# A change to a kernel

A Trainium2 kernel in raw Bass. Each change is traced through the code before it is run; then its result is given, and at the end why.

## The inputs

From the reference program:

~~~python
kernel_name = 'mk_decoder_preln_d1_seqx_r4_9a8624'
~~~

The reference program's inputs, by name, type and shape:

~~~text
x: float32 [8, 512, 256]
ctx_1024: float32 [8, 64, 256]
itok_BxS_8_8191: int32 [8, 512]
itok_BxS2_1_8191: int32 [8, 64]
mask_BxSxS2_if1: int32 [8, 512, 64]
L0_attn_Wq: float32 [256, 256]
L0_attn_Wk: float32 [256, 256]
L0_attn_Wv: float32 [256, 256]
L0_attn_Wf: float32 [256, 256]
L0_attn_g_norm_w: float32 [64]
L0_attn_Wo: float32 [256, 256]
L0_xattn_W_q: float32 [256, 256]
L0_xattn_W_k: float32 [256, 256]
L0_xattn_W_v: float32 [256, 256]
L0_xattn_W_o: float32 [256, 256]
L0_ffn_Wr: float32 [256, 8]
L0_ffn_W1: float32 [8, 256, 1024]
L0_ffn_W3: float32 [8, 256, 1024]
L0_ffn_W2: float32 [8, 1024, 256]
~~~

## The kernel

This version passes the check below. Parts that the changes do not touch are left out, as marked.

~~~python
from contextlib import ExitStack
import concourse.bass as bass
import numpy as np
from concourse import mybir
ALU = mybir.AluOpType
ACT = mybir.ActivationFunctionType
AX = mybir.AxisListType
F32 = mybir.dt.float32
I32 = mybir.dt.int32
U32 = mybir.dt.uint32
F32R = mybir.dt.float32r
BF16 = mybir.dt.bfloat16
P = 128
B, T, D = 8, 512, 256
NCH = B * T // P
CPB = T // P
KT = D // P
H, M = 4, 64
# ... lines 19 to 21 left out
XH, XD, KL = 16, 16, 64
HPT = P // XD
PAIRS = XH // 2
VW = 2 * XD + 2
XSCALE = 1.0 / 4.0
HIDDEN = 1.0e38
E, F, TOPK = 8, 1024, 2
CAP = -(-B * T * TOPK * 5 // (4 * E))
SLOTS = E * CAP
GS = 256
# ... lines 32 to 38 left out
PARTS = 3
ONES_AT = KL
PLACES_AT = KL + PARTS
# ... lines 42 to 48 left out
def decoder_layer(nc, x, qpos, kpos, mask, ctx_t, wq, wk, wv, wf, gnorm, wo,
                  xwq_t, xwk_t, xwv_t, xwo_t, wr, w1, w3, w2, out):
    key_dram = nc.dram_tensor("key_biases", (3, B * XH, KL), BF16, kind="Internal").ap()
    query_dram = nc.dram_tensor("query_places", (NCH, PARTS * PARTS, P), BF16, kind="Internal").ap()
    xe_dram = nc.dram_tensor("expert_rows", (SLOTS, ROW), F32, kind="Internal").ap()
    ctx = ExitStack()
    with ctx:
        def sb(name, shape, dt=F32):
            return ctx.enter_context(nc.sbuf_tensor(name, shape, dt))
        def sem(name):
            return ctx.enter_context(nc.semaphore(name))
        ident = sb("ident", [P, P])
        half = sb("half", [P, P])
        neg_half = sb("neg_half", [P, 4])
        idle_v, idle_g = sb("idle_v", [P, 1]), sb("idle_g", [P, 3])
        before_experts = ExitStack()
        def setup(name, shape, dt=F32):
            return before_experts.enter_context(nc.sbuf_tensor(name, shape, dt))
        slope_of, slope = setup("slope_of", [P, B, XH]), setup("slope", [P, 1])
        kp_i = setup("kp_i", [P, KL], I32)
        kp, kp_top, kb = setup("kp", [P, KL]), setup("kp_top", [P, 1]), setup("kb", [P, PARTS, KL])
        kb_part = setup("kb_part", [P, PARTS, KL], BF16)
        sl, sl_part = setup("sl", [P, PARTS, XH]), setup("sl_part", [P, PARTS, XH], BF16)
        sl_wide = setup("sl_wide", [P, PARTS, XH, KL], BF16)
        qp_i, qp = setup("qp_i", [P, NCH], I32), setup("qp", [P, NCH])
        qp_row = setup("qp_row", [P, PARTS, P])
        qp_part = setup("qp_part", [P, PARTS, P], BF16)
# ... lines 76 to 80 left out
        def part1(name, shape, dt=F32):
            return tiles1.enter_context(nc.sbuf_tensor(name, shape, dt))
        causal = part1("causal", [P, P])
        tri_half = part1("tri_half", [P, P])
        ones = part1("ones", [P, P])
        before = part1("before", [P, P], BF16)
# ... lines 87 to 89 left out
        pair_of = part1("pair_of", [P, 2])
        slopes = part1("slopes", [P, XH])
        expert_no = part1("expert_no", [P, E])
        w_in = part1("w_in", [P, KT, 4 * D])
        wo_raw = part1("wo_raw", [P, KT, D])
        gn = part1("gn", [P, 1])
        wo_s = part1("wo_s", [P, KT, D])
        xw = part1("xw", [P, 4, KT, D])
        wr_s = part1("wr_s", [P, KT, E])
        ctx_s = part1("ctx_s", [P, KT, B * KL])
        ctx2 = raw[0][:, :, :].rearrange("p k (b i n) -> p k b i n", b=B, i=2)
        key_rows = part1("key_rows", [P, XH, KL], BF16)
# ... lines 102 to 104 left out
        k_all = part1("k_all", [P, KT, B * KL])
        v_all = part1("v_all", [P, B, PAIRS, VW])
        xin = part1("xin", [P, 4, D])
        f_st, f_mv, f_var, f_rstd = (part1(t, [P, w]) for t, w in (("f_st", 6), ("f_mv", 2), ("f_var", 1), ("f_rstd", 1)))
# ... lines 109 to 151 left out
        both = part1("both", [P, E], BF16)
        taken = part1("taken", [P, E])
# ... lines 154 to 156 left out
        base = part1("base", [P, 2])
# ... lines 158 to 170 left out
        banks = ctx.enter_context(nc.psum_tensor("banks", [P, 8 * 512], F32))
        bank = [banks[:, i * 512:(i + 1) * 512] for i in range(8)]
        turns = [
# ... lines 174 to 176 left out
            [("vf", 0), ("ks_cols", 0), ("logits", 0), ("r_cols", 3)],
            [("o_cols", 1), ("values", 2), ("sums", 0)],
            [("x_scores0", 2), ("p_cols", 0)],
            [("x_scores1", 2), ("gates", 0), ("y", 1), ("e_cols1", 2), ("xq", 1)],
# ... lines 181 to 189 stand in the diff
            sem("parts_stored"), sem("sl_landed"), sem("key_rows_landed"), sem("places_landed"))
        small_made, ctx_doubled, ctx_mm, v_made = sem("small_made"), sem("ctx_doubled"), sem("ctx_mm"), sem("v_made")
        k_made = sem("k_made")
        x_landed = [sem(f"x_landed{i}") for i in range(4)]
        mask_landed = [sem(f"mask_landed{i}") for i in range(2)]
        def sems(names):
            return [sem(t) for t in names.split()]
        f_stats, f_vared, f_rstded, f_normed, f_cols_mm, f_cols_ok, qk_mm, vf_mm = sems(
# ... lines 198 to 202 left out
        logits_mm, lg_ok, lgm_ok, lgd_ok, be_ok, bsum_ok, brec_ok, bp_ok, p_mm, p_ok, mix_mm, mix_ok = sems(
            "logits_mm lg_ok lgm_ok lgd_ok be_ok bsum_ok brec_ok bp_ok p_mm p_ok mix_mm mix_ok")
# ... lines 205 to 231 left out
                def run(lag, work):
                    n = b * CPB + c - lag
                    if not isinstance(n, int) or 0 <= n < NCH:
                        work(n, (c - lag) % CPB, b + (c - lag) // CPB)
# ... lines 236 to 265 left out
        def splits(d, j, f):
            e, g = 2 * d + j // GPE, j % GPE
            if g in (1, 2, 3) and f in (3, 6) and not is_last(e, E - 1):
                return e + 1, (g - 1) * 2 + (f == 6)
            return None
        def later(n, k):
# ... lines 272 to 279 stand in the diff
        @block.sync
        def _(sp):
            def feat(w):
# ... lines 283 to 294 stand in the diff
            sp.dma_start(gn[M:2 * M, :], gcol).then_inc(w_landed, 16)
            for j, w in ((0, xwq_t), (3, xwo_t)):
                sp.dma_start(xw[:, j, :, :], feat(w)).then_inc(w_landed, 16)
            sp.dma_start(wr_s[:, :, :], feat(wr)).then_inc(w_landed, 16)
            sp.dma_start(qp_i[:, :], qpos).then_inc(w_landed, 16)
            for b in range(B):
                sp.dma_start(kp_i[b * XH:(b + 1) * XH, :], kpos[b:b + 1, :].to_broadcast([XH, KL])).then_inc(w_landed, 16)
# ... lines 302 to 313 left out
            def load_key_rows(b):
                if later(b, 1):
                    sp.wait_ge(xs_mm, b * CPB)
                sp.dma_start(key_rows[ONES_AT:ONES_AT + PARTS, :, :], key_dram[:, bass.ds(b * XH, XH), :])\
                  .then_inc(key_rows_landed, 16)
            def load_places(n):
                if later(n, 1):
# ... lines 321 to 339 stand in the diff
            def step(b, c, x_on=True):
# ... lines 341 to 351 left out
                if c == 1 and later(b, 1):
                    load_key_rows(b)
                if later(s, X2_LAG):
# ... lines 355 to 360 stand in the diff
            sp.wait_ge(sl_landed, 16 * PARTS)
            load_expert(0)
            with sp.Fori(2, B - 1) as b:
                for c in range(CPB):
# ... lines 365 to 389 left out
        def _(pool):
            pool.memset(empty[:, :], 0.0).then_inc(consts_made, 1)
            pool.wait_ge(consts_made, 1)
            pool.iota(empty[:, D:D + 1], [[0, 1]], base=SPARE, channel_multiplier=1,
# ... lines 394 to 422 stand in the diff
            pool.affine_select(out=slope_of[:, :, :],
                               in_=slopes[:, :].rearrange("p (b h) -> p b h", b=1).to_broadcast([P, B, XH]),
                               compare_op=ALU.is_equal, fill=0.0, base=0, pattern=[[-XH, B], [-1, XH]],
# ... lines 426 to 432 stand in the diff
            pool.wait_ge(consts_step, CONSTS)
            for j in range(PARTS):
                if j == 0:
                    pool.tensor_scalar(sl[:, 0, :], slopes[:, :], -1.0, None, ALU.mult).then_inc(sl_step, 1)
                else:
                    pool.tensor_tensor(sl[:, j, :], sl[:, j - 1, :], sl_part[:, j - 1, :], ALU.subtract).then_inc(sl_step, 1)
                pool.wait_ge(sl_step, 3 * j + 1)
                pool.tensor_copy(sl_part[:, j, :], sl[:, j, :]).then_inc(sl_step, 1)
# ... lines 441 to 455 stand in the diff
                power(n, r_var, r_rstd, r_vared, r_rstded, r_normed)
            def head_power(n, c, b):
                power(n, b_ms, b_rms, ms_ok, rms_ok, bw_ok)
# ... lines 459 to 487 left out
            def send_rows(n, c, b):
# ... lines 489 to 492 left out
                hold(0)
                for k in range(2):
                    pool.indirect_dma_start(
# ... lines 496 to 503 stand in the diff
                run(1, keys)
# ... lines 505 to 511 left out
            def add_rows(g, par):
                pool.wait_ge(y_ok, g + 1)
                for a in range(2):
# ... lines 515 to 518 left out
                    pool.indirect_dma_start(
                        out=out, out_offset=bass.IndirectOffsetOnAxis(ap=token[par][a][:, :], axis=0),
                        in_=y_s[:, par, a, :], in_offset=None, compute_op=ALU.add).then_inc(added, 16)
# ... lines 522 to 524 left out
            pool.wait_ge(added, NG * 32)
# ... lines 526 to 531 stand in the diff
                act.wait_ge(ready, n + 1)
                act.activation(dst, src, ACT.Copy, scale=amount).then_inc(done, 1)
# ... lines 534 to 538 left out
                evacuate(n, x_xnt[:, :, :], two(tile["x_cols"][:, 0:D]), x_cols_mm, xq_mm, x_cols_ok)
# ... lines 540 to 543 left out
                act.activation(query_rows[0:KL, :], tile["x_cols"][0:KL, D:D + P], ACT.Copy).then_inc(query_rows_ok, 1)
# ... lines 545 to 552 left out
            def ks_columns(n, c, b):
# ... lines 554 to 557 left out
                act.activation(s_t[:, :, :], two(tile["ks_cols"][:, D:2 * D]), ACT.Copy).then_inc(ks_ok, 1)
            def e_columns(n, c, b):
# ... lines 560 to 562 left out
                for k in range(2):
# ... lines 564 to 569 stand in the diff
                act.wait_ge(vf_mm, n + 1)
# ... lines 571 to 573 left out
                act.activation(v_s[:, c % 2, :], tile["vf"][:, 0:D], ACT.Copy).then_inc(v_ok, 1)
# ... lines 575 to 616 left out
                act.activation(b_sq[:, :, :], tile["read"][:, 0:D].rearrange("p (h m) -> p h m", h=H), ACT.Square)\
# ... lines 618 to 628 left out
            def step(run):
# ... lines 630 to 635 left out
                run(0, gates)
# ... lines 637 to 642 stand in the diff
                run(3, r_columns)
# ... lines 644 to 687 left out
        def _(dve):
            dve.memset(tile["sums"], 0.0)
            for t in (*hk, *hv):
# ... lines 691 to 742 stand in the diff
                hold()
# ... lines 744 to 747 left out
                dve.tensor_scalar(var[:, :], mv[:, 1:2], EPS, None, ALU.add).then_inc(vared_s, 1)
            def norm(n, src, dst, mv, rstd, rstded_s, normed_s):
                dve.wait_ge(rstded_s, n + 1)
                dve.tensor_scalar(dst, src, mv[:, 0:1], rstd[:, 0:1], ALU.subtract, ALU.mult).then_inc(normed_s, 1)
            def wide(t, n):
                return t.rearrange("p (h a) -> p h a", a=1).to_broadcast([P, t.shape[1], n])
            def heads(t):
                return t.rearrange("p (h m) -> p h m", h=H)
# ... lines 756 to 761 stand in the diff
            def f_norm(n, c, b):
                if later(n, 1):
                    dve.wait_ge(f_cols_mm, n)
                norm(n, xin[:, c, :], f_xn[:, :], f_mv, f_rstd, f_rstded, f_normed)
# ... lines 766 to 789 left out
            def start_states(n, c, b):
                if later(n, 1):
                    dve.wait_ge(z_ok, n)
                if later(n, 2):
                    dve.wait_ge(read_mm, n - 1)
                dve.wait_ge(decay_mm, n + 1)
                if c == 0:
                    dve.memset(hk[c % 2][:, :, :], 0.0)
                    dve.memset(hv[c % 2][:, :, :], 0.0).then_inc(h_ok, 1)
                else:
                    for i in range(2):
                        own = (slice(M * i, M * i + M), slice(0, 2), slice(M * i, M * i + M))
                        dve.tensor_tensor(hk[c % 2][own], zk[own], two(decay[:, :])[own], ALU.mult)
                        last = dve.tensor_tensor(
                            hv[c % 2][own], zv[own],
                            two(tile["decay_cols"][:, 0:D])[M * i:M * i + M, :, 0:1].to_broadcast([M, 2, M]), ALU.mult)
                    last.then_inc(h_ok, 1)
# ... lines 807 to 811 left out
            def causal_scores(n, c, b):
                if later(n, 1):
                    dve.wait_ge(logits_mm, n)
                dve.wait_ge(scores_mm, n + 1)
                dve.tensor_tensor(a_s[:, :, :].rearrange("p (m i) t -> p i m t", i=2), two_banks, causal_h, ALU.mult)\
                   .then_inc(a_ok, 1)
# ... lines 818 to 820 left out
                dve.tensor_tensor(lg[:, :, :], heads(tile["logits"][:, 0:D]), heads(up[:, c % 2, :]), ALU.mult).then_inc(lg_ok, 1)
# ... lines 822 to 833 left out
            def softmax_sum(n, c, b):
                dve.wait_ge(be_ok, n + 1)
                dve.tensor_reduce(b_sum[:, :], b_e[:, :, :], AX.X, ALU.add).then_inc(bsum_ok, 1)
                dve.wait_ge(bsum_ok, n + 1)
                dve.reciprocal(b_rec[:, :], b_sum[:, :]).then_inc(brec_ok, 1)
            def causal_mix(n, c, b):
                if later(n, 1):
                    dve.wait_ge(read_mm, n)
                dve.wait_ge(mix_mm, n + 1)
                dve.tensor_tensor(bt_s[:, :, :].rearrange("p (m i) t -> p i m t", i=2), two_banks, causal_h, ALU.mult)\
                   .then_inc(mix_ok, 1)
# ... lines 845 to 864 left out
                dve.tensor_tensor(b_o[:, :, :], heads(tile["read"][:, 0:D]), wide(b_w[:, :], M), ALU.mult)\
# ... lines 866 to 887 left out
                                  tile["values"][:, 0:PAIRS * VW].rearrange("p (j n) -> p j n", n=VW)[:, :, 2 * XD:VW],
# ... lines 889 to 897 left out
                    tile["values"][:, 0:PAIRS * VW].rearrange("p (j n) -> p j n", n=VW)[:, :, 0:2 * XD]
# ... lines 899 to 905 left out
                dve.tensor_tensor(x2[:, c % 2, :], tile["xy"][:, 0:D], x1[:, c % 2, :], ALU.add).then_inc(x2_ok, 1)
# ... lines 907 to 943 left out
            def places(n, c, b):
# ... lines 945 to 963 left out
                dve.tensor_tensor(slot_f[:, :], pos[:, :], base[:, :], ALU.add).then_inc(route_step, 1)
                dve.wait_ge(route_step, n * ROUTE_STEPS + 9)
                dve.tensor_copy(r_xn[:, c % 2, 0, D + 1:ROW], r_p[:, :])
# ... lines 967 to 975 stand in the diff
                run(2, x_maximum)
# ... lines 977 to 981 left out
                run(4, places)
# ... lines 983 to 989 stand in the diff
                run(0, causal_scores)
                run(1, x_norm)
# ... lines 992 to 1001 stand in the diff
                hi, lo = w_s[par][m]
                dve.tensor_tensor(lo[:, i, :], raw[m][:, i, :], hi[:, i, :], ALU.subtract).then_inc(w_lo_ok, 1)
# ... lines 1004 to 1065 left out
        def _(pe):
            def flip(dst, tiles, done):
                for i, t in enumerate(tiles):
                    last = pe.transpose(dst[0:t.shape[1], i * P:(i + 1) * P], t, ident[:, :])
                last.then_inc(done, 1)
            def product(dst, pairs):
                for i, (lhs, rhs) in enumerate(pairs):
                    last = pe.matmul(dst, lhs, rhs, start=(i == 0), stop=(i == len(pairs) - 1))
# ... lines 1074 to 1106 stand in the diff
                            [(w_in[:, k, m * P:(m + 1) * P], f_xnt[:, k, :]) for k in range(KT)])
                product(tile["qk"][:, D:2 * D], [(f_xnt[:, k, :], w_in[:, k, D:2 * D]) for k in range(KT)])\
                    .then_inc(qk_mm, 1)
# ... lines 1110 to 1119 left out
            def ks_columns(n, c, b):
                pe.wait_ge(s_ok, n + 1)
                pe.wait_ge(qk_ok, n + 1)
                bank_left(pe, "ks_cols", n)
                flip(tile["ks_cols"], halves(k_s[:, c % 2, :]) + halves(s_s[:, c % 2, :]), ks_mm)
            def sum_states(n, c, b):
                pe.wait_ge(v_ok, n + 1)
                bank_left(pe, "sums", n)
                for a, (keys, rows) in enumerate(((k_s, s_s), (s_s, v_s))):
                    for h in range(H):
                        i, cols = h % 2, slice(h * M, (h + 1) * M)
                        last = product(tile["sums"][M * i:M * i + M, a * D + h * M:a * D + (h + 1) * M],
                                       [(keys[:, c % 2, cols], rows[:, c % 2, cols])])
                last.then_inc(sums_mm, 1)
            def by_pair(names, keys, queries):
                for m in range(PAIRS1):
                    for i in range(2):
                        rows = slice(M * i, M * i + M)
                        last = product(tile[names[i]][:, m * P:(m + 1) * P], [(keys[rows, m, :], queries[rows, m, :])])
                return last
            def scores(n, c, b):
                pe.wait_ge(kt_ok, n + 1)
                for name in ("scores0", "scores1"):
                    bank_left(pe, name, n)
                by_pair(("scores0", "scores1"), k_t, q_t[:, c % 2, :, :]).then_inc(scores_mm, 1)
            def with_states(dst, queries, states, weights, rows, weights_ok, n):
                for m in range(PAIRS1):
# ... lines 1147 to 1149 left out
                    for h in (2 * m, 2 * m + 1):
                        cols = slice(h * M, (h + 1) * M)
                        last = pe.matmul(dst[:, cols], weights[:, h, :], rows[:, cols], start=False, stop=(h % 2 == 1))
                return last
            def logits(n, c, b):
                pe.wait_ge(h_ok, n + 1)
                bank_left(pe, "logits", n)
                last = with_states(tile["logits"], q_t[:, c % 2, :, :], hk[c % 2], a_s, s_s[:, c % 2, :], a_ok, n)
                last.then_inc(logits_mm, 1)
            def p_columns(n, c, b):
                pe.wait_ge(bp_ok, n + 1)
                bank_left(pe, "p_cols", n)
                flip(tile["p_cols"], halves(b_p), p_mm)
            def mix(n, c, b):
                pe.wait_ge(p_ok, n + 1)
                for name in ("mix0", "mix1"):
                    bank_left(pe, name, n)
                by_pair(("mix0", "mix1"), s_t, p_t).then_inc(mix_mm, 1)
            def read_out(n, c, b):
                pe.wait_ge(p_ok, n + 1)
                bank_left(pe, "read", n)
                last = with_states(tile["read"], p_t, hv[c % 2], bt_s, v_s[:, c % 2, :], mix_ok, n)
                last.then_inc(read_mm, 1)
            def o_columns(n, c, b):
                pe.wait_ge(bo_ok, n + 1)
                bank_left(pe, "o_cols", n)
# ... lines 1176 to 1186 stand in the diff
                pe.wait_ge(x_cols_ok, n + 1)
                bank_left(pe, "xq", n)
                for m in range(2):
                    last = product(tile["xq"][:, m * P:(m + 1) * P],
                                   [(xw[:, 0, k, m * P:(m + 1) * P], x_xnt[:, k, :]) for k in range(KT)])
                last.then_inc(xq_mm, 1)
# ... lines 1193 to 1225 left out
                    last = product(tile["values"][:, j * VW:(j + 1) * VW], [(e_t[:, j, :], v_bd[:, j, :])])
# ... lines 1227 to 1234 left out
                product(tile["xy"][:, 0:D], [(xo_t[:, k, :], xw[:, 3, k, :]) for k in range(KT)]).then_inc(xy_mm, 1)
# ... lines 1236 to 1239 left out
            def r_logits(n, c, b):
                pe.wait_ge(r_cols_ok, n + 1)
                bank_left(pe, "r_logits", n)
                product(tile["r_logits"][:, 0:E], [(r_xnt[:, k, :], wr_s[:, k, :]) for k in range(KT)]).then_inc(rlg_mm, 1)
            def counts(n, c, b):
                pe.wait_ge(both_ok, n + 1)
# ... lines 1246 to 1258 stand in the diff
                run(3, x_project_o)
# ... lines 1260 to 1268 stand in the diff
                run(0, p_columns)
# ... lines 1270 to 1276 stand in the diff
                if later(g, 1):
                    pe.wait_ge(xet_ok, g)
                flip(bank[0], [xe[:, par, a, k * P:(k + 1) * P] for k in range(KT) for a in range(2)], xet_mm)
# ... lines 1280 to 1339 left out
~~~

## The check

Each version is built for the chip and then run in the instruction-level simulator with its race detector on. The run must end, and the outputs must be finite and agree with the reference within bounds. A version can fail by a data race, a semaphore race, a deadlock, NaN or inf, wrong values, a read of memory that it has not written, or a refusal by the build. The simulator fills memory that was never written with NaN and refuses most reads of bytes that still belong to an earlier tile. The race detector takes semaphore waits and drains, with what follows from them, as order. Queue order serves between TensorE's matmuls and transposes, except in the row-tile case below; on another engine it does not order a compute instruction's write after an earlier compute instruction's read, whatever the distance. It also counts as data races, when nothing orders them, two engines on one PSUM bank and 32-partition quadrant, reads included; two matmuls from different row tiles of one tiling mode into one bank and quadrant; and two Pool instructions in which different Q7 cores both read or both write the same 16 partitions, the cores being counted from each operand's start partition. A wait on an engine's compute instruction covers its earlier compute instructions. Most reads of SBUF or PSUM bytes last written under another tensor's name are refused, padding included.

## Change 1, to the kernel above

~~~diff
--- before.py
+++ after.py
@@ -181,9 +181,12 @@
             [("r_logits", 4), ("xy", 3), ("x_cols", 1)],
         ]
         tile = {t: bank[i][:, :] for i, turn in enumerate(turns) for t, _ in turn}
+        KEYS_AT = ("x_cols", "read")
+        VALUES_AT = ("values", "p_cols", "x_cols", "read")
         x_scores_all = banks[:, 5 * 512:7 * 512].rearrange("p (h k) -> p h k", h=XH)
         two_banks = banks[:, 512:3 * 512].rearrange("p (i c) -> p i c", i=2)[:, :, 0:D].rearrange("p i (m t) -> p i m t", m=2)
         consts_made, w_landed, ctx_landed, zeros_sent = sem("consts_made"), sem("w_landed"), sem("ctx_landed"), sem("zeros_sent")
+        vf_landed, qk_landed, chunk_consts = sem("vf_landed"), sem("qk_landed"), sem("chunk_consts")
         consts_step = sem("consts_step")
         kb_step, sl_step, qp_step, qp_mm = sem("kb_step"), sem("sl_step"), sem("qp_step"), sem("qp_mm")
         parts_stored, sl_landed, key_rows_landed, places_landed = (
@@ -272,8 +275,9 @@
             return not isinstance(n, int) or n >= k
         def is_last(n, last):
             return isinstance(n, int) and n == last
-        CONSTS = 20 + XH
-        W_LOADS = 11 + B
+        CONSTS = 11 + XH
+        W_LOADS = 7 + B
+        CHUNK_CONSTS = 9
         x_rows = x.rearrange("b (c p) d -> (b c p) d", p=P)
         mask_rows = mask.rearrange("b t k -> (b t) k")
         block = ctx.enter_context(nc.Block())
@@ -283,12 +287,12 @@
                 return w.rearrange("(k p) n -> p k n", p=P)
             def load_x(n, c):
                 sp.dma_start(xin[:, c, :], x_rows[bass.ds(n * P, P), :]).then_inc(x_landed[c], 16)
+            load_x(0, 0)
+            for j, w, landed in ((2, wv, vf_landed), (3, wf, vf_landed), (0, wq, qk_landed), (1, wk, qk_landed)):
+                sp.dma_start(w_in[:, :, j * D:(j + 1) * D], feat(w)).then_inc(landed, 16)
             sp.dma_start(ctx_s[:, :, :], feat(ctx_t)).then_inc(ctx_landed, 16)
             for j, w in ((1, xwk_t), (2, xwv_t)):
                 sp.dma_start(xw[:, j, :, :], feat(w)).then_inc(ctx_landed, 16)
-            load_x(0, 0)
-            for j, w in enumerate((wq, wk, wv, wf)):
-                sp.dma_start(w_in[:, :, j * D:(j + 1) * D], feat(w)).then_inc(w_landed, 16)
             sp.dma_start(wo_raw[:, :, :], feat(wo)).then_inc(w_landed, 16)
             gcol = gnorm.rearrange("(m a) -> m a", a=1)
             sp.dma_start(gn[0:M, :], gcol).then_inc(w_landed, 16)
@@ -321,19 +325,20 @@
                     sp.wait_ge(xs_mm, n)
                 sp.dma_start(query_rows[PLACES_AT:BIAS_ROWS, :], query_dram[bass.ds(n, 1), :, :].rearrange("a r t -> (a r) t"))\
                   .then_inc(places_landed, 16)
-            sp.wait_ge(consts_step, CONSTS)
-            for j in range(PARTS):
-                sp.wait_ge(sl_step, 3 * j + 3)
-                rows = slice(PLACES_AT + j * PARTS, PLACES_AT + (j + 1) * PARTS)
-                sp.dma_start(key_rows[rows, :, :], sl_wide[0:PARTS, j, :, :]).then_inc(sl_landed, 16)
-            sp.wait_ge(kb_step, 9)
-            sp.dma_start(key_dram.rearrange("i p k -> p i k"), kb_part[:, :, :]).then_inc(parts_stored, 16)
-            sp.wait_ge(qp_step, 7)
-            for j in range(PARTS):
-                sp.dma_start(query_dram[:, j * PARTS:(j + 1) * PARTS, :], qp_part[0:NCH, :, :]).then_inc(parts_stored, 16)
-            sp.wait_ge(parts_stored, 64)
-            load_key_rows(0)
-            load_places(0)
+            def key_biases():
+                sp.wait_ge(consts_step, CONSTS)
+                for j in range(PARTS):
+                    sp.wait_ge(sl_step, 3 * j + 3)
+                    rows = slice(PLACES_AT + j * PARTS, PLACES_AT + (j + 1) * PARTS)
+                    sp.dma_start(key_rows[rows, :, :], sl_wide[0:PARTS, j, :, :]).then_inc(sl_landed, 16)
+                sp.wait_ge(kb_step, 9)
+                sp.dma_start(key_dram.rearrange("i p k -> p i k"), kb_part[:, :, :]).then_inc(parts_stored, 16)
+                sp.wait_ge(qp_step, 7)
+                for j in range(PARTS):
+                    sp.dma_start(query_dram[:, j * PARTS:(j + 1) * PARTS, :], qp_part[0:NCH, :, :]).then_inc(parts_stored, 16)
+                sp.wait_ge(parts_stored, 64)
+                load_key_rows(0)
+                load_places(0)
             def store_x2(n, par):
                 sp.wait_ge(x2_ok, n + 1)
                 sp.dma_start(out[bass.ds(n * P, P), :], x2[:, par, :]).then_inc(x2_stored[par], 16)
@@ -355,6 +360,8 @@
                     store_x2(s - X2_LAG, (c - X2_LAG) % 2)
             for c in range(2 * CPB):
                 step(c // CPB, c % CPB)
+                if c == 0:
+                    key_biases()
                 if c < 4:
                     empty_rows(c)
             sp.wait_ge(ctx_mm, 1 + B)
@@ -394,29 +401,41 @@
                       allow_small_or_imprecise_dtypes=True).then_inc(consts_made, 1)
             pool.iota(token_no[:, :], [[P, NCH]], base=0, channel_multiplier=1,
                       allow_small_or_imprecise_dtypes=True).then_inc(consts_made, 1)
-            pool.memset(ident[:, :], 0.0).then_inc(consts_step, 1)
-            pool.memset(ones[:, :], 1.0).then_inc(consts_step, 1)
+            def hold(i):
+                return pool.tensor_tensor(idle_g[:, i:i + 1], half[:, 0:1], half[:, 0:1], ALU.add)
+            def power(n, var, rstd, ready, done, used):
+                if later(n, 1):
+                    pool.wait_ge(used, n)
+                pool.wait_ge(ready, n + 1)
+                pool.tensor_tensor(rstd[:, :], var[:, :], neg_half[:, 0:var.shape[1]], ALU.pow).then_inc(done, 1)
+            def f_power(n, c, b):
+                power(n, f_var, f_rstd, f_vared, f_rstded, f_normed)
+            pool.memset(ident[:, :], 0.0).then_inc(chunk_consts, 1)
+            pool.memset(ones[:, :], 1.0).then_inc(chunk_consts, 1)
+            pool.memset(half[:, :], 0.5).then_inc(chunk_consts, 1)
+            pool.memset(neg_half[:, :], -0.5).then_inc(chunk_consts, 1)
+            pool.memset(taken[:, :], 0.0).then_inc(chunk_consts, 1)
+            pool.iota(expert_no[:, :], [[1, E]], base=0, channel_multiplier=0,
+                      allow_small_or_imprecise_dtypes=True).then_inc(chunk_consts, 1)
+            pool.wait_ge(chunk_consts, 3)
+            pool.affine_select(out=ident[:, :], in_=ident[:, :], compare_op=ALU.not_equal, fill=1.0,
+                               base=0, pattern=[[-1, P]], channel_multiplier=1).then_inc(chunk_consts, 1)
+            pool.affine_select(out=tri_half[:, :], in_=half[:, :], compare_op=ALU.is_ge, fill=-0.5,
+                               base=0, pattern=[[1, P]], channel_multiplier=-1).then_inc(chunk_consts, 1)
+            pool.affine_select(out=causal[:, :], in_=ones[:, :], compare_op=ALU.is_ge, fill=0.0,
+                               base=0, pattern=[[1, P]], channel_multiplier=-1).then_inc(chunk_consts, 1)
+            pool.wait_ge(chunk_consts, CHUNK_CONSTS)
+            f_power(0, 0, 0)
             pool.memset(all_b[:, :], 1.0).then_inc(consts_step, 1)
-            pool.memset(half[:, :], 0.5).then_inc(consts_step, 1)
-            pool.memset(neg_half[:, :], -0.5).then_inc(consts_step, 1)
-            pool.memset(taken[:, :], 0.0).then_inc(consts_step, 1)
             for h in range(XH):
                 pool.memset(slopes[:, h:h + 1], SLOPE[h]).then_inc(consts_step, 1)
-            pool.iota(expert_no[:, :], [[1, E]], base=0, channel_multiplier=0,
-                      allow_small_or_imprecise_dtypes=True).then_inc(consts_step, 1)
-            pool.wait_ge(consts_step, 7 + XH)
-            pool.affine_select(out=ident[:, :], in_=ident[:, :], compare_op=ALU.not_equal, fill=1.0,
-                               base=0, pattern=[[-1, P]], channel_multiplier=1).then_inc(consts_step, 1)
-            pool.affine_select(out=causal[:, :], in_=ones[:, :], compare_op=ALU.is_ge, fill=0.0,
-                               base=0, pattern=[[1, P]], channel_multiplier=-1).then_inc(consts_step, 1)
-            pool.affine_select(out=tri_half[:, :], in_=half[:, :], compare_op=ALU.is_ge, fill=-0.5,
-                               base=0, pattern=[[1, P]], channel_multiplier=-1).then_inc(consts_step, 1)
+            pool.wait_ge(consts_step, 1 + XH)
             pool.affine_select(out=before[:, :], in_=all_b[:, :], compare_op=ALU.is_gt, fill=0.0,
                                base=0, pattern=[[1, P]], channel_multiplier=-1).then_inc(consts_step, 1)
             for tile, n, w in ((diag16, HPT, XD), (pair_of, 2, KL)):
                 pool.affine_select(out=tile[:, :], in_=ones[:, 0:n], compare_op=ALU.is_ge, fill=0.0,
                                    base=0, pattern=[[-w, n]], channel_multiplier=1).then_inc(consts_step, 1)
-            pool.wait_ge(consts_step, 13 + XH)
+            pool.wait_ge(consts_step, 4 + XH)
             for tile, n, w in ((diag16, HPT, XD), (pair_of, 2, KL)):
                 pool.affine_select(out=tile[:, :], in_=tile[:, :], compare_op=ALU.is_ge, fill=0.0,
                                    base=w - 1, pattern=[[w, n]], channel_multiplier=-1).then_inc(consts_step, 1)
@@ -426,7 +445,7 @@
                                channel_multiplier=1).then_inc(consts_step, 1)
             pool.memset(key_rows[:, :, :], 0.0).then_inc(consts_step, 1)
             pool.memset(query_rows[:, :], 1.0).then_inc(consts_step, 1)
-            pool.wait_ge(consts_step, 18 + XH)
+            pool.wait_ge(consts_step, 9 + XH)
             pool.affine_select(out=key_rows[0:KL, :, :], in_=key_rows[0:KL, :, :], compare_op=ALU.not_equal, fill=1.0,
                                base=0, pattern=[[0, XH], [-1, KL]], channel_multiplier=1).then_inc(consts_step, 1)
             pool.tensor_tensor(diag4[:, :], diag16[:, 0:HPT // 2], diag16[:, HPT // 2:HPT], ALU.add).then_inc(consts_step, 1)
@@ -441,15 +460,6 @@
                 pool.wait_ge(sl_step, 3 * j + 2)
                 pool.tensor_copy(sl_wide[:, j, :, :], sl_part[:, j, :].rearrange("p (h a) -> p h a", a=1)
                                  .to_broadcast([P, XH, KL])).then_inc(sl_step, 1)
-            def hold(i):
-                return pool.tensor_tensor(idle_g[:, i:i + 1], half[:, 0:1], half[:, 0:1], ALU.add)
-            def power(n, var, rstd, ready, done, used):
-                if later(n, 1):
-                    pool.wait_ge(used, n)
-                pool.wait_ge(ready, n + 1)
-                pool.tensor_tensor(rstd[:, :], var[:, :], neg_half[:, 0:var.shape[1]], ALU.pow).then_inc(done, 1)
-            def f_power(n, c, b):
-                power(n, f_var, f_rstd, f_vared, f_rstded, f_normed)
             def x_power(n, c, b):
                 power(n, x_var, x_rstd, x_vared, x_rstded, x_normed)
             def r_power(n, c, b):
@@ -496,8 +506,11 @@
                         out=xe_dram, out_offset=bass.IndirectOffsetOnAxis(ap=send[:, par, k:k + 1], axis=0),
                         in_=r_xn[:, par, k, :], in_offset=None, bounds_check=SLOTS - 1, oob_is_err=False)\
                         .then_inc(sent[2 * par + k], 16)
+            def f_power_later(n, c, b):
+                if later(n, 1):
+                    f_power(n, c, b)
             def step(run):
-                run(0, f_power)
+                run(0, f_power_later)
                 run(2, values)
                 run(1, head_power)
                 run(4, send_rows)
@@ -526,6 +539,7 @@
         @block.scalar
         def _(act):
             act.preload_act_table_set("natural_log_exp_and_others")
+            act.wait_ge(chunk_consts, CHUNK_CONSTS)
             def evacuate(n, dst, src, ready, used, done, amount=1.0):
                 if later(n, 1):
                     act.wait_ge(used, n)
@@ -564,6 +578,12 @@
                     last = act.activation(e_t[:, 4 * k:4 * k + 4, :],
                                           tile[f"e_cols{k}"].rearrange("p (k t) -> p k t", k=4), ACT.Copy)
                 last.then_inc(et_ok, 1)
+            def context_keys(n, c, b):
+                if not later(n, 1):
+                    act.wait_ge(ctx_mm, 1)
+                    for k in range(KT):
+                        last = act.activation(k_all[:, k, :], tile[KEYS_AT[k]], ACT.Copy)
+                    last.then_inc(k_made, 1)
             def p_columns(n, c, b):
                 evacuate(n, p_t[:, :, :], two(tile["p_cols"][:, 0:D]), p_mm, read_mm, p_ok)
             def f_absolute(n, c, b):
@@ -637,6 +657,7 @@
                 run(1, o_columns)
                 run(2, x_exp)
                 run(0, ks_columns)
+                run(0, context_keys)
                 run(2, e_columns)
                 run(1, x_columns)
                 run(0, softmax_exp)
@@ -691,52 +712,6 @@
                 dve.memset(t[:, :, :], 0.0).then_inc(halves_zeroed, 1)
             def hold():
                 dve.memset(idle_v[:, :], 0.0)
-            dve.wait_ge(ctx_landed, 48)
-            for k in range(KT):
-                dve.tensor_copy(ctx2[:, k, :, :, :],
-                                ctx_s[:, k, :].rearrange("p (b a k) -> p b a k", b=B, a=1).to_broadcast([P, B, 2, KL]))\
-                   .then_inc(ctx_doubled, 1)
-            dve.wait_ge(consts_step, CONSTS)
-            dve.wait_ge(ctx_mm, 1)
-            for k in range(KT):
-                last = dve.tensor_copy(k_all[:, k, :], bank[k][:, :])
-            last.then_inc(k_made, 1)
-            for b in range(B):
-                dve.wait_ge(ctx_mm, 2 + b)
-                dve.tensor_tensor(
-                    v_all[:, b, :, 0:2 * XD].rearrange("p j (i d) -> p j i d", i=2),
-                    bank[2 + b % 6][:, 0:D].rearrange("p (j i d) -> p j i d", j=PAIRS, i=2),
-                    pair_of[:, :].rearrange("p (a i b) -> p a i b", a=1, b=1).to_broadcast([P, PAIRS, 2, XD]),
-                    ALU.mult).then_inc(v_made, 1)
-                dve.tensor_copy(v_all[:, b, :, 2 * XD:VW],
-                                pair_of[:, :].rearrange("p (a i) -> p a i", a=1).to_broadcast([P, PAIRS, 2]))\
-                   .then_inc(v_made, 1)
-            dve.wait_ge(w_landed, W_LOADS * 16)
-            for k in range(KT):
-                dve.tensor_scalar(wo_s[:, k, :], wo_raw[:, k, :], gn[:, 0:1], None, ALU.mult).then_inc(small_made, 1)
-            dve.tensor_copy(qp[:, :], qp_i[:, :]).then_inc(qp_step, 1)
-            dve.tensor_reduce(slope[:, :], slope_of[:, :, :].rearrange("p b h -> p (b h)"), AX.X, ALU.add).then_inc(kb_step, 1)
-            dve.tensor_copy(kp[:, :], kp_i[:, :]).then_inc(kb_step, 1)
-            dve.wait_ge(kb_step, 2)
-            dve.tensor_reduce(kp_top[:, :], kp[:, :], AX.X, ALU.max).then_inc(kb_step, 1)
-            dve.wait_ge(kb_step, 3)
-            hold()
-            dve.tensor_scalar(kb[:, 0, :], kp[:, :], kp_top[:, 0:1], slope[:, 0:1], ALU.subtract, ALU.mult).then_inc(kb_step, 1)
-            for i in range(PARTS):
-                dve.wait_ge(kb_step, 4 + 2 * i)
-                dve.tensor_copy(kb_part[:, i, :], kb[:, i, :]).then_inc(kb_step, 1)
-                if i < 2:
-                    dve.wait_ge(kb_step, 5 + 2 * i)
-                    dve.tensor_tensor(kb[:, i + 1, :], kb[:, i, :], kb_part[:, i, :], ALU.subtract).then_inc(kb_step, 1)
-            dve.wait_ge(qp_mm, 1)
-            dve.tensor_copy(qp_row[0:NCH, 0, :], bank[2][0:NCH, 0:P]).then_inc(qp_step, 1)
-            for i in range(PARTS):
-                dve.wait_ge(qp_step, 2 + 2 * i)
-                dve.tensor_copy(qp_part[0:NCH, i, :], qp_row[0:NCH, i, :]).then_inc(qp_step, 1)
-                if i < 2:
-                    dve.wait_ge(qp_step, 3 + 2 * i)
-                    dve.tensor_tensor(qp_row[0:NCH, i + 1, :], qp_row[0:NCH, i, :], qp_part[0:NCH, i, :], ALU.subtract)\
-                       .then_inc(qp_step, 1)
             def statistics(n, src, st, mv, var, step_s, vared_s, rstded_s):
                 dve.bn_stats(st[:, :], src).then_inc(step_s, 1)
                 dve.wait_ge(step_s, 2 * n + 1)
@@ -756,6 +731,51 @@
             def two(t):
                 return t.rearrange("p (k t) -> p k t", k=2)
             causal_h = causal[:, :].rearrange("p (a b t) -> p a b t", a=1, b=1).to_broadcast([P, 2, 2, P])
+            def double_context():
+                dve.wait_ge(ctx_landed, 48)
+                for k in range(KT):
+                    dve.tensor_copy(ctx2[:, k, :, :, :],
+                                    ctx_s[:, k, :].rearrange("p (b a k) -> p b a k", b=B, a=1).to_broadcast([P, B, 2, KL]))\
+                       .then_inc(ctx_doubled, 1)
+                dve.wait_ge(consts_step, CONSTS)
+            def context_values(part):
+                for b in range(part * B // 4, (part + 1) * B // 4):
+                    dve.wait_ge(ctx_mm, 2 + b // 2)
+                    dve.tensor_tensor(
+                        v_all[:, b, :, 0:2 * XD].rearrange("p j (i d) -> p j i d", i=2),
+                        tile[VALUES_AT[b // 2]][:, b % 2 * D:(b % 2 + 1) * D].rearrange("p (j i d) -> p j i d", j=PAIRS, i=2),
+                        pair_of[:, :].rearrange("p (a i b) -> p a i b", a=1, b=1).to_broadcast([P, PAIRS, 2, XD]),
+                        ALU.mult).then_inc(v_made, 1)
+                    dve.tensor_copy(v_all[:, b, :, 2 * XD:VW],
+                                    pair_of[:, :].rearrange("p (a i) -> p a i", a=1).to_broadcast([P, PAIRS, 2]))\
+                       .then_inc(v_made, 1)
+            def small_tables():
+                dve.wait_ge(w_landed, W_LOADS * 16)
+                for k in range(KT):
+                    dve.tensor_scalar(wo_s[:, k, :], wo_raw[:, k, :], gn[:, 0:1], None, ALU.mult).then_inc(small_made, 1)
+                dve.tensor_copy(qp[:, :], qp_i[:, :]).then_inc(qp_step, 1)
+                dve.tensor_reduce(slope[:, :], slope_of[:, :, :].rearrange("p b h -> p (b h)"), AX.X, ALU.add).then_inc(kb_step, 1)
+                dve.tensor_copy(kp[:, :], kp_i[:, :]).then_inc(kb_step, 1)
+                dve.wait_ge(kb_step, 2)
+                dve.tensor_reduce(kp_top[:, :], kp[:, :], AX.X, ALU.max).then_inc(kb_step, 1)
+                dve.wait_ge(kb_step, 3)
+                hold()
+                dve.tensor_scalar(kb[:, 0, :], kp[:, :], kp_top[:, 0:1], slope[:, 0:1], ALU.subtract, ALU.mult).then_inc(kb_step, 1)
+                for i in range(PARTS):
+                    dve.wait_ge(kb_step, 4 + 2 * i)
+                    dve.tensor_copy(kb_part[:, i, :], kb[:, i, :]).then_inc(kb_step, 1)
+                    if i < 2:
+                        dve.wait_ge(kb_step, 5 + 2 * i)
+                        dve.tensor_tensor(kb[:, i + 1, :], kb[:, i, :], kb_part[:, i, :], ALU.subtract).then_inc(kb_step, 1)
+                dve.wait_ge(qp_mm, 1)
+                dve.tensor_copy(qp_row[0:NCH, 0, :], tile["xy"][0:NCH, 0:P]).then_inc(qp_step, 1)
+                for i in range(PARTS):
+                    dve.wait_ge(qp_step, 2 + 2 * i)
+                    dve.tensor_copy(qp_part[0:NCH, i, :], qp_row[0:NCH, i, :]).then_inc(qp_step, 1)
+                    if i < 2:
+                        dve.wait_ge(qp_step, 3 + 2 * i)
+                        dve.tensor_tensor(qp_row[0:NCH, i + 1, :], qp_row[0:NCH, i, :], qp_part[0:NCH, i, :], ALU.subtract)\
+                           .then_inc(qp_step, 1)
             def f_statistics(n, c, b):
                 dve.wait_ge(x_landed[c], (n - c) * 4 + 16)
                 statistics(n, xin[:, c, :], f_st, f_mv, f_var, f_stats, f_vared, f_rstded)
@@ -967,9 +987,26 @@
                 dve.tensor_tensor(r_xn[:, c % 2, 1, D + 1:ROW], r_p[:, :], r_e[:, :], ALU.mult)
                 dve.wait_ge(route_step, n * ROUTE_STEPS + ROUTE_STEPS)
                 dve.tensor_tensor(send[:, c % 2, :], slot_f[:, :], off_f[:, :], ALU.add).then_inc(slots_ok, 1)
+            def f_norm_and_context(n, c, b):
+                f_norm(n, c, b)
+                if not later(n, 1):
+                    double_context()
+            def states_and_values(n, c, b):
+                if not later(n, 1):
+                    context_values(0)
+                start_states(n, c, b)
+            def sum_and_values(n, c, b):
+                softmax_sum(n, c, b)
+                if not later(n, 1):
+                    for part in (1, 2, 3):
+                        context_values(part)
+            def mix_and_tables(n, c, b):
+                causal_mix(n, c, b)
+                if not later(n, 1):
+                    small_tables()
             def step(run):
                 run(0, f_statistics)
-                run(0, f_norm)
+                run(0, f_norm_and_context)
                 run(1, end_states)
                 run(1, head_squares)
                 run(1, head_squares2)
@@ -983,7 +1020,7 @@
                 run(0, queries_keys)
                 run(0, slot_values)
                 run(3, residual2)
-                run(0, start_states)
+                run(0, states_and_values)
                 run(3, r_statistics)
                 run(1, residual1)
                 run(1, x_statistics)
@@ -992,10 +1029,10 @@
                 run(3, r_norm)
                 run(0, slot_logits)
                 run(0, gate_probs)
-                run(0, softmax_sum)
+                run(0, sum_and_values)
                 run(2, x_denominators)
                 run(2, x_outputs)
-                run(0, causal_mix)
+                run(0, mix_and_tables)
             def split_weights(e, par, piece):
                 m, i = piece // 2, piece % 2
                 dve.wait_ge(w_hi_ok, e * PIECES + piece + 1)
@@ -1074,33 +1111,37 @@
                 return last
             def halves(t):
                 return [t[:, k * P:(k + 1) * P] for k in range(2)]
-            pe.wait_ge(ctx_landed, 48)
-            for m in range(KT):
-                last = product(bank[m][:, :], [(xw[:, 1, k, m * P:(m + 1) * P], ctx_s[:, k, :]) for k in range(KT)])
-            last.then_inc(ctx_mm, 1)
-            pe.wait_ge(ctx_doubled, KT)
-            for b in range(B):
-                if b >= 6:
-                    pe.wait_ge(v_made, 2 * (b - 5))
-                product(bank[2 + b % 6][:, 0:D], [
-                    (ctx2[:, k, b, :, :].rearrange("p a k -> p (a k)"), xw[:, 2, k, :]) for k in range(KT)]).then_inc(ctx_mm, 1)
-            pe.wait_ge(consts_step, CONSTS)
-            pe.wait_ge(w_landed, W_LOADS * 16)
-            pe.wait_ge(qp_step, 1)
-            pe.transpose(bank[2][0:NCH, 0:P], qp[:, :], ident[:, :]).then_inc(qp_mm, 1)
-            pe.wait_ge(qp_step, 2)
-            pe.wait_ge(small_made, 2)
-            pe.wait_ge(k_made, 1)
-            pe.wait_ge(v_made, 2 * B)
+            def context_keys():
+                pe.wait_ge(ctx_landed, 48)
+                for m in range(KT):
+                    last = product(tile[KEYS_AT[m]],
+                                   [(xw[:, 1, k, m * P:(m + 1) * P], ctx_s[:, k, :]) for k in range(KT)])
+                last.then_inc(ctx_mm, 1)
+                pe.wait_ge(ctx_doubled, KT)
+            def context_values(part):
+                for b in range(part * B // 4, (part + 1) * B // 4):
+                    last = product(tile[VALUES_AT[b // 2]][:, b % 2 * D:(b % 2 + 1) * D], [
+                        (ctx2[:, k, b, :, :].rearrange("p a k -> p (a k)"), xw[:, 2, k, :]) for k in range(KT)])
+                last.then_inc(ctx_mm, 1)
+            def query_positions():
+                pe.wait_ge(w_landed, W_LOADS * 16)
+                pe.wait_ge(qp_step, 1)
+                pe.wait_ge(v_made, 2 * B)
+                pe.transpose(tile["xy"][0:NCH, 0:P], qp[:, :], ident[:, :]).then_inc(qp_mm, 1)
+            pe.wait_ge(chunk_consts, CHUNK_CONSTS)
             def f_columns(n, c, b):
                 pe.wait_ge(f_normed, n + 1)
                 bank_left(pe, "f_cols", n)
                 flip(tile["f_cols"], halves(f_xn), f_cols_mm)
             def project_vf(n, c, b):
                 pe.wait_ge(f_cols_ok, n + 1)
+                if not later(n, 1):
+                    pe.wait_ge(vf_landed, 32)
                 bank_left(pe, "vf", n)
                 product(tile["vf"], [(f_xnt[:, k, :], w_in[:, k, 2 * D:4 * D]) for k in range(KT)]).then_inc(vf_mm, 1)
             def project_qk(n, c, b):
+                if not later(n, 1):
+                    pe.wait_ge(qk_landed, 32)
                 bank_left(pe, "qk", n)
                 for m in range(2):
                     product(tile["qk"][:, m * P:(m + 1) * P],
@@ -1176,11 +1217,15 @@
                 flip(tile["o_cols"], halves(b_o[:, :, :].rearrange("p h m -> p (h m)")), o_mm)
             def project_o(n, c, b):
                 pe.wait_ge(o_ok, n + 1)
+                if not later(n, 1):
+                    pe.wait_ge(small_made, 2)
                 bank_left(pe, "y", n)
                 product(tile["y"][:, 0:D], [(o_t[:, k, :], wo_s[:, k, :]) for k in range(2)]).then_inc(y_mm, 1)
             def x_columns(n, c, b):
                 pe.wait_ge(x_normed, n + 1)
                 pe.wait_ge(hid_ok, n + 1)
+                if not later(n, 1):
+                    pe.wait_ge(qp_step, 2)
                 bank_left(pe, "x_cols", n)
                 flip(tile["x_cols"], halves(x_xn) + [hid[:, :]], x_cols_mm)
             def x_queries(n, c, b):
@@ -1246,13 +1291,34 @@
                 bank_left(pe, "counts", n)
                 product(tile["counts"][:, 0:E], [(before[:, :], both[:, :])])
                 product(tile["counts"][:, E:2 * E], [(all_b[:, :], both[:, :])]).then_inc(cnt_mm, 1)
+            def project_qk_and_context(n, c, b):
+                project_qk(n, c, b)
+                if not later(n, 1):
+                    context_keys()
+                    context_values(0)
+            def scores_and_values(n, c, b):
+                scores(n, c, b)
+                if not later(n, 1):
+                    context_values(1)
+            def logits_and_values(n, c, b):
+                logits(n, c, b)
+                if not later(n, 1):
+                    pe.wait_ge(k_made, 1)
+                    context_values(2)
+                    context_values(3)
+            def read_and_positions(n, c, b):
+                if not later(n, 1):
+                    pe.wait_ge(v_made, 2 * B)
+                read_out(n, c, b)
+                if not later(n, 1):
+                    query_positions()
             def step(run):
                 run(2, x_scores)
                 run(0, f_columns)
                 run(4, r_logits)
                 run(3, xo_columns)
                 run(0, project_vf)
-                run(0, project_qk)
+                run(0, project_qk_and_context)
                 run(1, o_columns)
                 run(4, counts)
                 run(0, sum_gates)
@@ -1260,9 +1326,9 @@
                 run(0, decay_columns)
                 run(0, ks_columns)
                 run(1, project_o)
-                run(0, scores)
+                run(0, scores_and_values)
                 run(2, e_columns)
-                run(0, logits)
+                run(0, logits_and_values)
                 run(1, x_columns)
                 run(2, values)
                 run(3, r_columns)
@@ -1270,7 +1336,7 @@
                 run(1, x_queries)
                 run(0, mix)
                 run(0, sum_states)
-                run(0, read_out)
+                run(0, read_and_positions)
             over_chunks(pe, step)
             def columns(g, par):
                 pe.wait_ge(xe_landed[par], (g - par) * 8 + 16)
~~~

### Trace

1. Hunks in diff order.
- Tables: `KEYS_AT`, `VALUES_AT`, and semaphores `vf_landed`, `qk_landed`, `chunk_consts`.
- Counts: `CONSTS` 20+XH to 11+XH, `W_LOADS` 11+B to 7+B, `CHUNK_CONSTS = 9`.
- SP: x and the four `w_in` pieces load first, on their own semaphores; `key_biases()` is wrapped and called after step 0.
- Pool: nine constants move to `chunk_consts`, `f_power(0,0,0)` is pulled forward, waits are renumbered, and `f_power_later` skips n = 0.
- ACT: a wait on `chunk_consts`; `context_keys` copies two PSUM banks into `k_all`.
- DVE: the prologue is split into `double_context`, `context_values(part)` and `small_tables`, hung on chunk 0 stages.
- PE: the prologue is split likewise, with new waits in `project_vf`, `project_qk`, `project_o`, `x_columns` and before `read_out`.

2. Banks. `turns` has three entries left out, then vf/ks_cols/logits/r_cols, o_cols/values/sums, x_scores0/p_cols, x_scores1/..., r_logits/xy/x_cols. Eight entries and `x_scores_all = banks[:, 5 * 512:7 * 512]` make these banks 3 to 7. So values is bank 4, p_cols bank 5, x_cols and xy bank 7. `read` lies among banks 0 to 2, and its entry is left out.

3. Do the constant counts agree? `chunk_consts` gets six increments (ident, ones, half, neg_half, taken, expert_no) and three selects: 9. The wait at 3 covers ident, ones and half, the selects' inputs. `consts_step`: all_b 1, slopes 16, giving 1+XH; `before` and two selects give 4+XH; two selects, slope_of, key_rows and query_rows give 9+XH; two more give 11+XH. Both constants match. `w_landed`: wo, two gn, two xw, wr and qpos are 7, plus B. This closes.

4. Can the early `f_power` lock Pool? It waits `f_vared` from DVE's `f_statistics(0)`, which needs `x_landed[0]`, now issued first. DVE's `f_norm` needs `f_rstded`, which this call gives. `double_context` waits `CONSTS` only after `f_norm`, and Pool goes on to those constants after `f_power`. There is no cycle. `neg_half` is covered by the wait on 9.

5. Does `key_biases` lock SP? It needs `kb_step` 9 and `qp_step` 7 from DVE's `small_tables`, after `causal_mix(0)`. That needs `qp_mm`, from `query_positions` after `read_out(0)`; `read_out` needs `mix_ok` from `causal_mix(0)`, which comes before the tables, and `qp_step` 1 comes from DVE before it waits for `qp_mm`. What SP's step(0,0) loads is partly left out; the printed waits form no cycle.

6. `ctx_mm`: keys give 1, parts 0 to 3 give 2 to 5. DVE waits `2 + b // 2`: b = 0,1 wait 2; b = 2,3 wait 3; b = 6,7 wait 5. The counts are right. Each part puts two 256-column products in one bank; the second starts after the first has ended, so its clearing of the written bits hurts nothing.

7. Keys. PE writes bank 7 and `read` after `project_qk(0)`; ACT's `context_keys` waits `ctx_mm` 1 and raises `k_made`. PE waits `k_made` before parts 2 and 3 overwrite those banks. The question whether `read` shares a bank with `scores0` or another early tile rests on left-out entries and is left there.

8. Part 0, bank 4. DVE reads it in `states_and_values`, before `start_states` raises `h_ok`. The next writer seen in bank 4 at chunk 0 is `sum_states`, later on PE than `logits`, which waits `h_ok` ≥ 1. That wait covers the earlier DVE reads. Closed by `pe.wait_ge(h_ok, n + 1)`.

9. Parts 2 and 3. `read_and_positions` waits `v_made` 16 before `read_out`, and `query_positions` does so before writing xy in bank 7. `x_columns` is lag 1, a step later on PE, and so behind both. Closed for these.

10. Part 1, bank 5. PE writes it in `scores_and_values(0)`. DVE reads it in `sum_and_values(0)`: first `softmax_sum`, ending in `dve.reciprocal(...).then_inc(brec_ok, 1)`, then `for part in (1, 2, 3): context_values(part)`. The next PE writer of bank 5 is `p_columns(0)`, printed after `logits` and `r_columns` in the PE step: `pe.wait_ge(bp_ok, n + 1)`, `bank_left(pe, "p_cols", n)`, `flip(tile["p_cols"], halves(b_p), p_mm)`. Does anything put that flip after the DVE reads?

11. Who makes `b_p`? It needs `b_e`, so it follows `be_ok`. The tail of the DVE step is printed without a gap: after `sum_and_values` come `x_denominators` and `x_outputs` at lag 2 and `mix_and_tables`. `causal_mix` waits `mix_mm`, which on PE follows p_columns, so it cannot make `b_p`. The multiplication is in `gate_probs`, whose lines are left out and which DVE runs before `sum_and_values`. Its increment `bp_ok` is issued on DVE before the bank 5 reads, so it covers none of them.

12. Could `bank_left` help? Its body is left out and unchanged. The preceding tenant of bank 5 in `turns` is x_scores0 at lag 2, which has no chunk before n = 0; an unchanged helper does not name `v_made`, whose only printed PE waits are in `read_and_positions` and `query_positions`, both after `p_columns`. The waits PE passes earlier are `h_ok`, `a_ok` and `k_made`; the first two come from DVE work before `softmax_sum`, or from scores, and `k_made` from ACT. None follows the reads of b = 2, 3.

13. So at chunk 0, after `bp_ok`, two paths run at once. DVE reads `tile["p_cols"][:, 0:256]` and `[:, 256:512]` for b = 2 and 3, all 128 partitions. PE transposes `b_p` into columns 0 to 255 of the same bank. The Trainium skill's PSUM page says that two engines on one bank and quadrant at once collide, without arbitration. Here the bytes overlap too, so it is also a write over an unfinished read.

14. Remaining places. `project_o` waits `small_made` 2, and `x_columns` waits `qp_step` 2, which follows DVE's read of xy bank 7. ACT's PSUM copies into SBUF are legal operands. `project_vf` and `project_qk` wait 32 for two loads each. These close.

15. Weighing. Counts, loads and the other three value banks are ordered by printed waits. Bank 5 is not: its DVE readers were placed behind the increment that releases its next PE writer, while the `v_made` waits sit only in `read_and_positions` and `query_positions`. A happens-before detector should report this whatever the timing; only the unseen `bank_left` or `b_p` lines could alter it. The forecast is a data race on bank 5 between `context_values(1)` on DVE and `p_columns(0)` on PE.

Verdict before the run: it fails with a data race (chance of passing: 9 in 100).

### Result

The version failed with a data race.

~~~text
PsumBankConflict: PSUM bank conflict (core 0): DVE READ(banks) and the earlier PE WRITE(banks) both use PSUM bank 5, partitions 0-31, and nothing orders them: the earlier instruction is PE instruction #50 and engine DVE is only synchronized with PE instructions through #40.
Prior Instruction I-8085 :  PE Matmult out=[dt.float32@banks_set+2688:[[4096, 128], [1, 128]]] in=[dt.float32@ident_set:[[128, 128], [1, 128]], dt.float32@b_p_set+128:[[256, 128], [1, 128]]] start_tensor_calc=True stop_tensor_calc=True is_transpose=True tile_size=(128, 128) tile_position=(0, 0)  update:S[p_mm]++1
Current Instruction I-4025 : DVE TensorTensor wait:S[ctx_mm]>=3 out=[dt.float32@v_all_set+544:[[2176, 128], [34, 8], [1, 32]]] in=[dt.float32@banks_set+2560:[[4096, 128], [1, 256]], dt.float32@pair_of_set:[[2, 128], [0, 8], [1, 2], [0, 16]]] op=AluOpType.mult  update:S[v_made]++1
~~~

## Trying a fix

Steps 10 to 13 found this fault. DVE's read at 2560 waiting `ctx_mm` >= 3 is b = 2; PE #50 at 2688 is the second `b_p` half of `flip`, and DVE's knowledge of PE ends at #40. The flip needs a `v_made` wait at chunk 0.

~~~diff
--- before.py
+++ after.py
@@ -1200,4 +1200,6 @@
             def p_columns(n, c, b):
                 pe.wait_ge(bp_ok, n + 1)
+                if not later(n, 1):
+                    pe.wait_ge(v_made, 2 * B)
                 bank_left(pe, "p_cols", n)
                 flip(tile["p_cols"], halves(b_p), p_mm)
~~~

A count of 8 would cover bank 5; 2 * B covers all value reads, including those in `read`, before `mix`. DVE needs `ctx_mm` up to 5, all issued by PE before `p_columns`, so no cycle forms. A fault hidden later, in left-out readers of `v_all` or in the deferred tables and loads, remains the main risk, but the printed waits there look complete. Chance of passing: 77 in 100.

The patched version deadlocked.

~~~text
DeadlockException: Deadlock detected!
simulate(): machine quiescent with 8 timeline(s) still parked — deadlock:
  The program has branches, so an instruction said to be still to come may never run.
  Core 0: SP is stuck at I-149 (EventSemaphore, just before kernel.py:315): ctx_mm (Sem118) is 5 and must be >= 9. Everything found on this core that adds to it has run; PE I-8082 (Matmult, kernel.py:1110) is the last in program order.
  Core 0: PE is stuck at I-9726 (EventSemaphore, just before kernel.py:1252): places_landed (Sem115) is 112 and must be >= 128. SP I-187 (DMACopy, kernel.py:326) would add 16, but comes 13 instructions after I-149, where SP is stuck; 8 more instructions would add to it.
[cut]
~~~

### A second try, on top of the first

The first fault is gone: the run passed chunk 0 and reached one that it hid. SP waits for `ctx_mm` >= 9 in `sp.wait_ge(ctx_mm, 1 + B)`, with B = 8. The change merged the value products' increments: `context_keys` adds 1 and four calls of `context_values` add 1 each, so the count stops at 5, as the message says. The same SP queue holds the next `places_landed` DMA, I-187, behind that wait, so PE stops at 112 of 128; the rest of the message is cut. Step 6 recounted only DVE's waits. The wait precedes `load_expert(0)`, which likely reuses `raw`, where `ctx2` lives, so it must stand for the last value product. That is count 5, or 1 + B // 2. The other printed waits on `ctx_mm` ask for 1 to 5 and fit.

~~~diff
--- before.py
+++ after.py
@@ -365,5 +365,5 @@
                 if c < 4:
                     empty_rows(c)
-            sp.wait_ge(ctx_mm, 1 + B)
+            sp.wait_ge(ctx_mm, 1 + B // 2)
             sp.wait_ge(sl_landed, 16 * PARTS)
             load_expert(0)
~~~

Count 5 is reached in `logits_and_values(0)` and still covers every PE read of `ctx2`, so SP goes on to `load_expert(0)` and the later place loads. The first try's wait stays and was passed in the run. The rest of the loop, the expert part and the final values have not run yet; a stale count in a left-out line there is the remaining risk. Chance of passing: 85 in 100.

The patched version passed the check.

The run confirms both edits together in the simulator; the first edit alone deadlocked, the second was not run alone, and the patched version was not run on a chip. The patch cures: the first wait is real order, and the second now asks for a count that the increments reach. `2 * B` in `p_columns` is more than bank 5 needs (8 would cover it), so the flip also waits for parts 2 and 3. It leaves the `v_made` wait in `read_and_positions` redundant. False in the first try: "the printed waits there look complete"; SP's printed wait asked for 9. The `raw` reuse was guessed from left-out lines.

## Why change 1 failed

The deciding rule, from the message and the Trainium skill's PSUM page, is that two engines may not use one bank and quadrant unordered. An increment issued before a read does not cover that read. The unchanged kernel was protected by `pe.wait_ge(v_made, 2 * B)`, passed before any chunk work.

The second fault has its own rule: a wait for at least a count can pass only if the increments on that semaphore reach it. Before the change `ctx_mm` got one increment for the keys and one for each of the eight values, so 9 was reached.

Both matter on a chip. For the first, that page reports wrong data on collision, and the flip overwrites columns 0 to 255, which b = 2 may still need, depending on timing. For the second, the wait could never be met, so the kernel would hang.

The trace in hindsight. Steps 10 to 13 decided it; bank, parts and engines agree with the message. False: step 15, "Counts, loads and the other three value banks are ordered by printed waits". Step 6's own count ends at 5, while SP still waited for 9, and the first try's run stopped there. False: step 12, "The waits PE passes earlier are `h_ok`, `a_ok` and `k_made`"; `kt_ok`, `ctx_doubled` and others are passed too, though none printed covers the reads. Steps 7, 11 and 12 rested on left-out lines: the bank of `read`, the maker of `b_p`, `bank_left`. The first result settles that nothing in `bank_left` ordered this pair, and confirms bank 5.

To carry over. When prologue work is moved into borrowed PSUM banks between pipeline stages, check for each bank that its next use by another engine is ordered, directly or through other waits, after the borrowed reads. An increment issued before those reads does not give that order. When the increments of a semaphore are merged, recount every wait on it, on every engine.
